# A change to a kernel

A Trainium2 kernel in Tile for eight cores. Each change is traced through the code before it is run; then its result is given, and at the end why.

## The inputs

From the reference program:

~~~python
kernel_name = 'mk_flamingo_gated_d2_seqx_r4_bcbec6'
~~~

The reference program's inputs, by name, type and shape, before any split over the cores:

~~~text
x: bfloat16 [4, 512, 512]
ctx_2048: bfloat16 [4, 512, 512]
g_xattn: bfloat16 [2]
g_ffn: bfloat16 [2]
L0_xattn_w: bfloat16 [512]
L0_xattn_u: bfloat16 [512]
L0_ffn_w1: bfloat16 [2048, 512]
L0_ffn_w2: bfloat16 [2048, 512]
L0_ffn_w3: bfloat16 [512, 2048]
L1_xattn_wq: bfloat16 [512, 512]
L1_xattn_bq: bfloat16 [512]
L1_xattn_wkv: bfloat16 [1024, 512]
L1_xattn_bkv: bfloat16 [1024]
L1_xattn_wp: bfloat16 [512, 512]
L1_xattn_bp: bfloat16 [512]
L1_ffn_gamma: bfloat16 [512]
L1_ffn_W: bfloat16 [512, 512]
~~~

## The kernel

This version passes the check below.

~~~python
import numpy as np
import concourse.bass as bass
import concourse.tile as tile
from concourse import mybir
from concourse.masks import make_identity
F32 = mybir.dt.float32
BF = mybir.dt.bfloat16
I8 = mybir.dt.int8
AF = mybir.ActivationFunctionType
ALU = mybir.AluOpType
AX = mybir.AxisListType
ALLC = ("core_a", "core_b", "hbm")
GROUPS = [list(range(8))]
MAGIC = 12582912.0
P = 128
N1 = 1536 + 8
N2 = 2048 + 8
N3 = 768 + 8
def input_shard_spec():
    return {
        "x": (("core_a", "core_b"), None, None),
        "ctx_2048": (("core_a", "core_b"), None, None),
        "L0_ffn_w1": (ALLC, None),
        "L0_ffn_w2": (ALLC, None),
        "L0_ffn_w3": (None, ALLC),
        "L1_xattn_wq": (ALLC, None),
        "L1_xattn_wkv": (ALLC, None),
        "L1_xattn_wp": (ALLC, None),
        "L1_ffn_W": (ALLC, None),
    }
def kernel(tc, ins, outs):
    nc = tc.nc
    out = outs[0]
    V, S, G, T = nc.vector, nc.scalar, nc.gpsimd, nc.tensor
    with (
        tc.sbuf_pool(name="const", bufs=1) as cp,
        tc.sbuf_pool(name="work", bufs=1) as wp_,
        tc.tile_pool(name="psum", bufs=1, space=bass.MemoryType.PSUM) as pp,
    ):
        _body(nc, tc, ins, out, V, S, G, T, cp, wp_, pp)
def _body(nc, tc, ins, out, V, S, G, T, cp, wk, pp):
    def ct(shape, dt, name, tag=None):
        return cp.tile(shape, dt, name=name, tag=tag or name)
    def wt(shape, dt, name, bufs=2):
        return wk.tile(shape, dt, name=name, tag=name, bufs=bufs)
    def ps_mm(dt=F32, shape=(P, 512)):
        return pp.tile(list(shape), dt, name="mm", tag="mm", bufs=4)
    def ps_tr(dt=BF, shape=(P, 1024)):
        return pp.tile(list(shape), dt, name="tr", tag="tr", bufs=2)
    def ps_acc(dt=F32, shape=(P, 512)):
        return pp.tile(list(shape), dt, name="acc", tag="acc", bufs=1)
    def ps_pv(dt=F32, shape=(P, 512)):
        return pp.tile(list(shape), dt, name="pv", tag="pv", bufs=1)
    ins = {k: (v[:] if len(v.shape) == 1 else v[:, :] if len(v.shape) == 2 else v[:, :, :]) for k, v in ins.items()}
    S.preload_act_table_set("natural_log_exp_and_others")
    pid = nc.sync.partition_id()
    h = pid % 2
    x_d, c_d = ins["x"][0], ins["ctx_2048"][0]
    w1s = ct([P, 2, 512], BF, "w1s")
    w2s = ct([P, 2, 512], BF, "w2s")
    w3s = ct([P, 4, 256], BF, "w3s")
    wkvs = ct([P, 512], BF, "wkvs")
    qps = ct([P, 512], BF, "qps")
    Ws = ct([64, 512], BF, "Ws")
    xt = ct([P, 4, 512], BF, "xt")
    cx = ct([P, 4, 512], BF, "cx")
    gs = ct([P, 4], BF, "gs")
    sv = ct([16, P], BF, "sv")
    bv1 = ct([1, 512], BF, "bv1")
    bp_bc = ct([P, 512], BF, "bp_bc")
    gam = ct([P, 512], BF, "gam")
    nc.sync.dma_start(out=xt[:, 2:4, :], in_=x_d[bass.ds(256 - h * 256, 256), :].rearrange("(j p) c -> p j c", p=P))
    nc.sync.dma_start(out=xt[:, 0:2, :], in_=x_d[bass.ds(h * 256, 256), :].rearrange("(j p) c -> p j c", p=P))
    nc.scalar.dma_start(out=wkvs[:], in_=ins["L1_xattn_wkv"])
    nc.scalar.dma_start(out=w1s[:], in_=ins["L0_ffn_w1"].rearrange("(j p) c -> p j c", p=P))
    nc.scalar.dma_start(out=sv[0:4, :], in_=ins["L0_xattn_w"].rearrange("(j p) -> j p", p=P))
    nc.scalar.dma_start(out=sv[4:8, :], in_=ins["L0_xattn_u"].rearrange("(j p) -> j p", p=P))
    nc.scalar.dma_start(out=sv[8:12, :], in_=ins["L1_xattn_bq"].rearrange("(j p) -> j p", p=P))
    nc.scalar.dma_start(out=sv[12:16, :], in_=ins["L1_xattn_bkv"][0:512].rearrange("(j p) -> j p", p=P))
    nc.sync.dma_start(out=w2s[:], in_=ins["L0_ffn_w2"].rearrange("(j p) c -> p j c", p=P))
    nc.sync.dma_start(out=cx[:, 2:4, :], in_=c_d[bass.ds(256 - h * 256, 256), :].rearrange("(j p) c -> p j c", p=P))
    nc.sync.dma_start(out=cx[:, 0:2, :], in_=c_d[bass.ds(h * 256, 256), :].rearrange("(j p) c -> p j c", p=P))
    nc.sync.dma_start(out=qps[0:64, :], in_=ins["L1_xattn_wq"])
    nc.sync.dma_start(out=qps[64:128, :], in_=ins["L1_xattn_wp"])
    nc.sync.dma_start(out=w3s[:], in_=ins["L0_ffn_w3"].rearrange("(j p) c -> p j c", p=P))
    nc.sync.dma_start(out=Ws[:], in_=ins["L1_ffn_W"])
    nc.sync.dma_start(out=gs[:, 0:2], in_=ins["g_xattn"].partition_broadcast(P))
    nc.sync.dma_start(out=gs[:, 2:4], in_=ins["g_ffn"].partition_broadcast(P))
    nc.sync.dma_start(out=bv1[:], in_=ins["L1_xattn_bkv"][512:1024].unsqueeze(0))
    nc.sync.dma_start(out=bp_bc[:], in_=ins["L1_xattn_bp"].partition_broadcast(P))
    nc.sync.dma_start(out=gam[:], in_=ins["L1_ffn_gamma"].partition_broadcast(P))
    ident = ct([P, P], BF, "ident")
    make_identity(nc, ident[:])
    hm = ct([P, 8], F32, "hm")
    V.memset(hm[:], 0.0)
    for r in (1, 3, 5, 7):
        V.memset(hm[:, r:r + 1], 1.0)
    hsel = ct([P, 2], F32, "hsel")
    pv = nc.vector.partition_id()
    V.tensor_copy(hsel[:, 0:1], hm[:, bass.ds(pv, 1)])
    V.tensor_scalar(hsel[:, 1:2], hsel[:, 0:1], 1.0, 1.0e38, op0=ALU.subtract, op1=ALU.mult)
    ones32 = ct([P, P], F32, "ones32")
    V.memset(ones32[:], 1.0)
    onesb = ct([1, P], BF, "onesb")
    V.memset(onesb[:], 1.0)
    iot = ct([P, 256], F32, "iot")
    G.iota(iot[:], pattern=[[-1, 256]], base=255, channel_multiplier=0, allow_small_or_imprecise_dtypes=True)
    Vaug = ct([P, 4, 16, 33], BF, "Vaug")
    G.memset(Vaug[:, :, :, 32:33], 1.0)
    send1 = ct([P, N1], BF, "send1")
    send2 = ct([P, N2], BF, "send2")
    send3 = ct([P, N3], BF, "send3")
    E1 = ct([P, 8, N1], BF, "E1")
    E2_ = ct([P, 8, N2], BF, "E2_")
    E3 = ct([P, 8, N3], BF, "E3")
    junk = ct([P, 1024], BF, "junk")
    junk2 = ct([P, 256], BF, "junk2")
    sums = ct([P, 4], F32, "sums")
    V.memset(sums[:], 0.0)
    V.memset(send1[:, 1536:N1], 0.0)
    V.memset(send2[:, 2048:N2], 0.0)
    V.memset(send3[:, 768:N3], 0.0)
    mhalf = ct([P, 1], F32, "mhalf")
    V.memset(mhalf[:], -0.5)
    def rsqrt(outp, inp, eps):
        v = wt([P, 1], F32, "rsv", 4)
        V.tensor_scalar(v[:], inp, eps, None, op0=ALU.add)
        G.tensor_tensor(outp, v[:], mhalf[:], op=ALU.pow)
    def stats(src, name):
        st = wt([P, 6], F32, name + "st")
        mv = wt([P, 2], F32, name + "mv")
        V.bn_stats(st[:], src)
        V.bn_aggr(mv[:], st[:])
        return mv
    def pack_sums(dst, sums):
        d = dst.rearrange("p (n two) -> p n two", two=2)
        V.tensor_copy(d[:, :, 0], sums)
        V.tensor_tensor(d[:, :, 1], sums, d[:, :, 0], op=ALU.subtract)
    kn = ct([P, 4, 512], BF, "kn")
    kT = ct([P, 2, 4, 256], BF, "kT")
    cT = ct([P, 4, 2, 256], BF, "cT")
    O = ct([P, 4, 257], F32, "O")
    Pst = ct([P, 4, 257], F32, "Pst")
    Qst = ct([P, 4, 257], F32, "Qst")
    car = ct([P, 4, 4], F32, "car")
    oc, noc, pc, qc = (car[:, i, :] for i in range(4))
    ex = ct([P, 4, 256], F32, "ex")
    iw = ct([P, 4, 256], F32, "iw")
    sc = ct([P, 16], F32, "sc")
    w32, u32 = sc[:, 0:4], sc[:, 4:8]
    bqs = ct([P, 4], F32, "bqs")
    yT = ct([P, 4, 256], BF, "yT")
    KT = ct([P, 4, 512], BF, "KT", "kn")
    tg = ct([P, 4], F32, "tg")
    qm = ct([P, 2], F32, "qm")
    qi = ct([P, 512], I8, "qi")
    qpq = ct([P, 512], BF, "qpq")
    def early_ps():
        return pp.tile([P, 1024], BF, name="mm", tag="mm", bufs=4)
    def flip_weight(src, n):
        tp = early_ps()
        for kc in range(4):
            for j in range(n):
                T.transpose(tp[:, (kc * n + j) * 128:(kc * n + j + 1) * 128], src(j, kc), ident[:])
        return tp
    def abs_sum(src, n, rows=P):
        w = src.shape[1]
        S.activation(junk[0:rows, 0:w], src, AF.Abs, accum_out=sums[0:rows, n:n + 1])
    def ln_apply(i, mv, rs):
        V.tensor_scalar(kn[:, i, :], xt[:, i, :], mv[:, 0:1], rs[:], op0=ALU.subtract, op1=ALU.mult)
    def flip_tokens(src, hf):
        tp = early_ps()
        for j in range(4):
            for t in range(2):
                T.transpose(tp[:, j * 256 + t * 128: j * 256 + t * 128 + 128], src[:, hf * 2 + t, j * 128:(j + 1) * 128], ident[:])
        return tp[:].rearrange("p (j t) -> p j t", j=4)
    order = tc.manual_schedule(engines={mybir.EngineType.PE, mybir.EngineType.Activation, mybir.EngineType.DVE, mybir.EngineType.Pool})
    order.__enter__()
    cc_block = tc.collective(replica_groups=GROUPS, shared_outs=[E1[:], E2_[:], E3[:]], sems=3)
    cc = cc_block.__enter__()
    sem1, sem2, sem3 = cc.sems
    mvs = {}
    for i in (2, 3, 0, 1):
        mv = wt([P, 2], F32, "l1mv", 4)
        st = wt([P, 6], F32, "l1st", 4)
        V.bn_stats(st[:], xt[:, i, :])
        V.bn_aggr(mv[:], st[:])
        rs = wt([P, 1], F32, "l1rs", 4)
        rsqrt(rs[:], mv[:, 1:2], 1e-5)
        mvs[i] = (mv, rs)
        if i == 0:
            for k in (2, 3):
                ln_apply(k, *mvs[k])
    tw_ = flip_weight(lambda j, kc: wkvs[:, kc * 128:(kc + 1) * 128], 1)
    S.copy(send1[:, 0:512], tw_[:, 0:512])
    tw_ = flip_weight(lambda j, kc: w1s[:, j, kc * 128:(kc + 1) * 128], 2)
    S.activation(send1[:, 512:1536], tw_[:], AF.Sign)
    abs_sum(w1s[:].rearrange("p j c -> p (j c)"), 0)
    abs_sum(w2s[:].rearrange("p j c -> p (j c)"), 1)
    inc1 = cc.remote_dma_broadcast_einops(E1[:], send1[:], remote_sem=sem1, repeat="R p f -> S p R f")
    sp = ps_tr()
    T.transpose(sp[:, 0:16], sv[:], ident[0:16, 0:16])
    for k in (0, 1):
        ln_apply(k, *mvs[k])
    V.tensor_copy(sc[:], sp[:, 0:16])
    for j in range(4):
        V.tensor_scalar(iw[:, j, :], iot[:], w32[:, j:j + 1], None, op0=ALU.mult)
    ko = flip_tokens(kn, 1)
    S.copy(kT[:, 1], ko)
    abs_sum(w3s[:].rearrange("p j c -> p (j c)"), 2)
    kw = flip_tokens(kn, 0)
    S.copy(kT[:, 0], kw)
    tw2 = flip_weight(lambda j, kc: w2s[:, j, kc * 128:(kc + 1) * 128], 2)
    for j in range(4):
        V.tensor_tensor_reduce(ex[:, j, :], iw[:, j, :], kT[:, 1, j, :], scale=1.0, scalar=-3.0e38, op0=ALU.add, op1=ALU.max, accum_out=oc[:, j:j + 1])
    V.tensor_scalar(O[:, :, 0], oc, hsel[:, 0:1], hsel[:, 1:2], op0=ALU.mult, op1=ALU.add)
    V.tensor_scalar(noc, oc, -1.0, None, op0=ALU.mult)
    S.activation(send2[:, 0:1024], tw2[:], AF.Sign)
    co = flip_tokens(cx, 1)
    tw3 = early_ps()
    for b in range(2):
        for j in range(4):
            T.transpose(tw3[:, b * 512 + j * 128: b * 512 + j * 128 + 128], w3s[:, j, b * 128:(b + 1) * 128], ident[:])
    cw = flip_tokens(cx, 0)
    for j in range(4):
        V.tensor_tensor_scan(O[:, j, 1:257], w32[:, j:j + 1].to_broadcast([P, 256]), kT[:, 0, j, :], O[:, j, 0:1], op0=ALU.add, op1=ALU.max)
    exb = [wt([P, 256], BF, "exb", 4) for j in range(4)]
    for j in range(4):
        S.activation(exb[j][:], ex[:, j, :], AF.Exp, bias=noc[:, j:j + 1], accum_out=qc[:, j:j + 1])
    S.copy(cT[:, :, 1, :], co)
    S.activation(send2[:, 1024:2048], tw3[:], AF.Sign)
    A2 = ct([P, 4, 256], F32, "A2")
    E2, Rd = ex, iw
    E2b = ct([P, 4, 256], BF, "E2b")
    Rb = ct([P, 4, 256], BF, "Rb")
    On, Op = O[:, :, 1:257], O[:, :, 0:256]
    for j in range(4):
        G.tensor_tensor(A2[:, j, :], Op[:, j, :], On[:, j, :], op=ALU.subtract)
        G.tensor_tensor(Rd[:, j, :], kT[:, 0, j, :], Op[:, j, :], op=ALU.subtract)
    pack_sums(send2[:, 2048:2054], sums[:, 0:3])
    cc.wait_inc(sem1, inc1, acquire=[E1[:]])
    inc2 = cc.remote_dma_broadcast_einops(E2_[:], send2[:], remote_sem=sem2, repeat="R p f -> S p R f")
    for j in range(4):
        V.tensor_tensor(E2[:, j, :], kT[:, 0, j, :], On[:, j, :], op=ALU.subtract)
    for j in range(4):
        V.tensor_tensor_reduce(junk2[:], exb[j][:], cT[:, j, 1, :], scale=1.0, scalar=0.0, op0=ALU.mult, op1=ALU.add, accum_out=pc[:, j:j + 1])
    V.tensor_scalar(Pst[:, :, 0], pc, hsel[:, 0:1], None, op0=ALU.mult)
    V.tensor_scalar(Qst[:, :, 0], qc, hsel[:, 0:1], None, op0=ALU.mult)
    nu, de = {}, {}
    def s1(j):
        S.activation(E2b[:, j, :], E2[:, j, :], AF.Exp)
        S.activation(A2[:, j, :], A2[:, j, :], AF.Exp, bias=w32[:, j:j + 1])
        V.tensor_scalar(Rd[:, j, :], Rd[:, j, :], u32[:, j:j + 1], 40.0, op0=ALU.add, op1=ALU.min)
        S.activation(Rb[:, j, :], Rd[:, j, :], AF.Exp)
    def s2(j):
        vO = cT[:, j, 0, :]
        Ev = wt([P, 256], BF, "Ev")
        Rv = wt([P, 256], BF, "Rv")
        nu[j] = wt([P, 256], F32, "nu", 3)
        de[j] = wt([P, 256], F32, "de", 3)
        V.tensor_tensor_scan(Qst[:, j, 1:257], A2[:, j, :], E2b[:, j, :], Qst[:, j, 0:1], op0=ALU.mult, op1=ALU.add)
        G.tensor_tensor(de[j][:], Rb[:, j, :], Qst[:, j, 0:256], op=ALU.add)
        V.tensor_tensor(Ev[:], E2b[:, j, :], vO, op=ALU.mult)
        V.tensor_tensor(Rv[:], Rb[:, j, :], vO, op=ALU.mult)
        V.tensor_tensor_scan(Pst[:, j, 1:257], A2[:, j, :], Ev[:], Pst[:, j, 0:1], op0=ALU.mult, op1=ALU.add)
        (V if j == 3 else G).tensor_tensor(nu[j][:], Rv[:], Pst[:, j, 0:256], op=ALU.add)
        S.activation(de[j][:], de[j][:], AF.Ln)
        S.activation(de[j][:], de[j][:], AF.Exp, scale=-1.0)
    def s3(j):
        V.tensor_tensor(yT[:, j, :], nu[j][:], de[j][:], op=ALU.mult)
    wkvT = E1[:, :, 0:512].rearrange("p r (k o) -> p r k o", k=4)
    w1T = E1[:, :, 512:1536].rearrange("p r (k o) -> p r k o", k=4)
    w2T = E2_[:, :, 0:1024].rearrange("p r (k o) -> p r k o", k=4)
    w3T = E2_[:, :, 1024:2048].rearrange("p r (b o) -> p r b o", b=2)
    qpT = E3[:, :, 0:512].rearrange("p r (k o) -> p r k o", k=4)
    WT = E3[:, :, 512:768]
    s1(0)
    S.copy(cT[:, :, 0, :], cw)
    pks = []
    for g in range(4):
        pk = ps_mm()
        for kc in range(4):
            T.matmul(pk[:], lhsT=wkvT[:, g, kc, :], rhs=cT[:, kc].rearrange("p a t -> p (a t)"), start=(kc == 0), stop=(kc == 3))
        pks.append(pk)
    s1(1)
    s2(0)
    s1(2)
    V.tensor_reduce(qm[:, 0:1], qps[:], axis=AX.X, op=ALU.max, apply_absolute_value=True)
    V.tensor_scalar(qm[:, 0:1], qm[:, 0:1], 1.0 / 127.0, 1e-8, op0=ALU.mult, op1=ALU.max)
    V.reciprocal(qm[:, 1:2], qm[:, 0:1])
    V.tensor_scalar(qi[:], qps[:], qm[:, 1:2], None, op0=ALU.mult)
    V.tensor_scalar(qpq[:], qi[:], qm[:, 0:1], None, op0=ALU.mult)
    twq = ps_tr()
    for kc in range(4):
        T.transpose(twq[:, kc * 128:(kc + 1) * 128], qpq[:, kc * 128:(kc + 1) * 128], ident[:])
    for kc in range(4):
        T.transpose(twq[:, 512 + kc * 64:512 + (kc + 1) * 64], Ws[:, kc * 128:(kc + 1) * 128], ident[0:64, 0:64])
    abs_sum(Ws[:], 3, 64)
    s1(3)
    s2(1)
    s3(0)
    S.copy(send3[:, 0:768], twq[:, 0:768])
    pack_sums(send3[:, 768:770], sums[:, 3:4])
    inc3 = cc.remote_dma_broadcast_einops(E3[:], send3[:], remote_sem=sem3, repeat="R p f -> S p R f")
    cc.wait_inc(sem2, inc2, acquire=[E2_[:]])
    cc.wait_inc(sem3, inc3, acquire=[E3[:]])
    cc_block.__exit__(None, None, None)
    for g in range(4):
        if g == 1:
            s2(2)
            s3(1)
        S.activation(KT[:, g, :], pks[g][:], AF.Identity, bias=sc[:, 12 + g:13 + g])
    V.tensor_scalar(tg[:], gs[:], 20.0, -20.0, op0=ALU.min, op1=ALU.max)
    S.activation(tg[:], tg[:], AF.Exp, scale=2.0)
    s2(3)
    S.preload_act_table_set("exp_and_others")
    V.tensor_scalar(tg[:], tg[:], 1.0, None, op0=ALU.add)
    V.reciprocal(tg[:], tg[:])
    V.tensor_scalar(tg[:], tg[:], -2.0, 1.0, op0=ALU.mult, op1=ALU.add)
    V.tensor_scalar(bqs[:], sc[:, 8:12], float(1.0 / np.sqrt(32.0)), None, op0=ALU.mult)
    s3(2)
    s3(3)
    tpx = [ps_tr(), ps_tr()]
    for t in range(2):
        for j in range(4):
            T.transpose(tpx[t][:, j * 128:(j + 1) * 128], yT[:, j, t * 128:(t + 1) * 128], ident[:])
    def vproj(m):
        pk = ps_mm()
        for kc in range(4):
            T.matmul(pk[:], lhsT=cT[:, kc, m // 2, (m % 2) * 128:(m % 2) * 128 + 128], rhs=wkvT[:, 4:8, kc, :], start=(kc == 0), stop=False)
        T.matmul(pk[:], lhsT=onesb[:], rhs=bv1[:], start=False, stop=True)
        S.copy(Vaug[:, m, :, 0:32], pk[:].rearrange("p (h d) -> p h d", h=16))
    part = ct([P, 4], F32, "part")
    scl = ct([P, 6], F32, "scl")
    def scales2():
        for n in range(3):
            V.tensor_reduce(part[:, n:n + 1], E2_[:, :, 2048 + 2 * n:2050 + 2 * n], axis=AX.XY, op=ALU.add)
        pa = ps_pv()
        T.matmul(pa[:, 0:3], lhsT=ones32[:], rhs=part[:, 0:3], start=True, stop=True)
        V.tensor_scalar(scl[:, 0:1], pa[:, 0:1], 1.0 / (2048 * 512), 0.5, op0=ALU.mult, op1=ALU.mult)
        V.tensor_scalar(scl[:, 1:2], pa[:, 1:2], 1.0 / (2048 * 512), scl[:, 0:1], op0=ALU.mult, op1=ALU.mult)
        V.tensor_scalar(scl[:, 2:3], pa[:, 2:3], 1.0 / (2048 * 512), tg[:, 2:3], op0=ALU.mult, op1=ALU.mult)
    def transpose_rows(src, dst):
        tp = ps_tr()
        for j in range(4):
            T.transpose(tp[:, j * 128:(j + 1) * 128], src[:, j * 128:(j + 1) * 128], ident[:])
        S.copy(dst, tp[:, 0:512].rearrange("p (j t) -> p j t", j=4))
    def group_quant(src3, eng, name):
        gm = wt([P, 3, 8], F32, name + "g")
        V.tensor_reduce(gm[:, 0, :], src3, axis=AX.X, op=ALU.max, apply_absolute_value=True)
        V.tensor_scalar(gm[:, 1, :], gm[:, 0, :], 1e-5, 1.0 / 127.0, op0=ALU.max, op1=ALU.mult)
        V.reciprocal(gm[:, 2, :], gm[:, 1, :])
        qi_ = wt([P, 8, 64], I8, name + "i")
        V.tensor_tensor(qi_[:], src3, gm[:, 2, :].unsqueeze(2).to_broadcast([P, 8, 64]), op=ALU.mult)
        q = wt([P, 8, 64], BF, name + "q")
        eng.tensor_tensor(q[:], qi_[:], gm[:, 1, :].unsqueeze(2).to_broadcast([P, 8, 64]), op=ALU.mult)
        return q[:].rearrange("p g e -> p (g e)")
    x1 = ct([P, 2, 512], F32, "x1")
    xqT = ct([P, 2, 4, 128], BF, "xqT")
    lnst = {}
    def ln2a(t):
        V.scalar_tensor_tensor(x1[:, t, :], tpx[t][:, 0:512], tg[:, 0:1], xt[:, t, :], op0=ALU.mult, op1=ALU.add)
        mv = stats(x1[:, t, :], "l2")
        rs = wt([P, 1], F32, "l2rs")
        rsqrt(rs[:], mv[:, 1:2], 1e-5)
        lnst[t] = mv, rs
    def ln2b(t):
        mv, rs = lnst[t]
        xn = wt([P, 8, 64], F32, "xn")
        V.tensor_scalar(xn[:].rearrange("p g e -> p (g e)"), x1[:, t, :], mv[:, 0:1], rs[:], op0=ALU.subtract, op1=ALU.mult)
        q = group_quant(xn[:], V, "xq")
        transpose_rows(q, xqT[:, t])
    x2 = ct([P, 2, 512], F32, "x2", "Qst")
    x2b = ct([P, 2, 512], F32, "x2b", "iw")
    x3 = ct([P, 2, 512], F32, "x3", "ex")
    res = ct([P, 2, 512], BF, "res", "w1s")
    every = [None, None]
    o_ = ct([P, 2, 16, 32], F32, "o_", "cx")
    WQ = ct([P, 8, 4, 64], BF, "WQ", "Pst")
    wqT = ct([P, 4, 512], BF, "wqT", "xt")
    tw = ct([P, 1], F32, "tw")
    wsc = ct([P, 1], F32, "wsc")
    pgu, ths, acc, hq = {}, {}, {}, {}
    def F1(t, c):
        pg, pu = ps_mm(), ps_mm()
        for kc in range(4):
            T.matmul(pg[:], lhsT=xqT[:, t, kc, :], rhs=w1T[:, 2 * c:2 * c + 2, kc, :], start=(kc == 0), stop=(kc == 3))
        for kc in range(4):
            T.matmul(pu[:], lhsT=xqT[:, t, kc, :], rhs=w2T[:, 2 * c:2 * c + 2, kc, :], start=(kc == 0), stop=(kc == 3))
        th = wt([P, 512], F32, "th")
        S.activation(th[:], pg[:], AF.Tanh, scale=scl[:, 0:1])
        pgu[t, c], ths[t, c] = (pg, pu), th
    def F2(t, c):
        (pg, pu), th = pgu[t, c], ths[t, c]
        V.scalar_tensor_tensor(th[:], th[:], 1.0, pg[:], op0=ALU.add, op1=ALU.mult)
        hh = wt([P, 8, 64], F32, "hh")
        V.scalar_tensor_tensor(hh[:].rearrange("p g e -> p (g e)"), pu[:], scl[:, 1:2], th[:], op0=ALU.mult, op1=ALU.mult)
        hq[t, c] = group_quant(hh[:], G, "hq")
    def ffn_back(t, c, hq, acc):
        hT = wt([P, 4, 128], BF, "hT")
        transpose_rows(hq, hT[:])
        for j in range(4):
            k = c * 4 + j
            T.matmul(acc[:], lhsT=hT[:, j, :], rhs=w3T[:, k // 2, k % 2, :], start=(k == 0), stop=(k == 15))
    def ffn_out(t, acc):
        V.scalar_tensor_tensor(x2[:, t, :], acc[:], scl[:, 2:3], x1[:, t, :], op0=ALU.mult, op1=ALU.add)
    def late_weights():
        V.tensor_reduce(part[:, 3:4], E3[:, :, 768:770], axis=AX.XY, op=ALU.add)
        pa = ps_pv()
        T.matmul(pa[:, 0:1], lhsT=ones32[:], rhs=part[:, 3:4], start=True, stop=True)
        V.tensor_scalar(scl[:, 3:4], pa[:, 0:1], 1.0 / (512 * 512), 1e-5, op0=ALU.mult, op1=ALU.add)
        V.reciprocal(wsc[:], scl[:, 3:4])
        V.tensor_tensor(tw[:], scl[:, 3:4], tg[:, 3:4], op=ALU.mult)
        for kc in range(4):
            G.tensor_copy(wqT[:, kc, :].rearrange("p (r o) -> p r o", r=8), qpT[:, :, kc, 0:64])
    def ternary():
        Wi = ct([P, 8, 256], I8, "Wi", "w3s")
        G.tensor_scalar(Wi[:], WT, wsc[:, 0:1], 0.0, op0=ALU.mult, op1=ALU.add)
        S.activation(WQ[:].rearrange("p r k o -> p r (k o)"), Wi[:], AF.Sign)
    def row_scale(mx, name, mul, add=None, floor=None):
        rm = wt([P, 2], F32, name)
        if floor is not None:
            V.tensor_scalar(rm[:, 0:1], mx, mul, floor, op0=ALU.mult, op1=ALU.max)
        else:
            V.tensor_scalar(rm[:, 0:1], mx, add, mul, op0=ALU.add, op1=ALU.mult)
        V.reciprocal(rm[:, 1:2], rm[:, 0:1])
        return rm
    qT = ct([P, 2, 4, 128], BF, "qT")
    def q1(t):
        mv = stats(x2[:, t, :], "l3")
        rs = wt([P, 1], F32, "l3rs")
        rsqrt(rs[:], mv[:, 1:2], 1e-5)
        lnst[t] = mv, rs
    def q2(t):
        mv, rs = lnst[t]
        xn = wt([P, 512], F32, "xn")
        V.tensor_scalar(xn[:], x2[:, t, :], mv[:, 0:1], rs[:], op0=ALU.subtract, op1=ALU.mult)
        mx = wt([P, 1], F32, "mx")
        V.tensor_reduce(mx[:], xn[:], axis=AX.X, op=ALU.max, apply_absolute_value=True)
        rm = row_scale(mx[:], "rmq", 1.0 / 127.0, floor=1e-8)
        xi = wt([P, 512], I8, "xi")
        V.tensor_scalar(xi[:], xn[:], rm[:, 1:2], None, op0=ALU.mult)
        xb = wt([P, 512], BF, "xb")
        V.tensor_scalar(xb[:], xi[:], rm[:, 0:1], None, op0=ALU.mult)
        lnst[t] = xb
    def q3(t):
        xb = lnst[t]
        xaT = wt([P, 4, 128], BF, "xaT")
        transpose_rows(xb, xaT[:])
        pq = ps_mm()
        for g in range(4):
            for kc in range(4):
                T.matmul(pq[:, g * 128:(g + 1) * 128], lhsT=wqT[:, kc, g * 128:(g + 1) * 128], rhs=xaT[:, kc, :], start=(kc == 0), stop=(kc == 3))
        for g in range(4):
            S.activation(qT[:, t, g, :], pq[:, g * 128:(g + 1) * 128], AF.Identity, bias=bqs[:, g:g + 1], scale=float(1.0 / np.sqrt(32.0)))
        V.scalar_tensor_tensor(x2b[:, t, :], bp_bc[:], tg[:, 1:2], x2[:, t, :], op0=ALU.mult, op1=ALU.add)
    def attention(t):
        pend = []
        state = {}
        def scores(hp):
            pn = wt([P, 2, 512], BF, "pn", 3)
            for e in range(2):
                hd = 2 * hp + e
                g, r = hd // 4, slice(32 * (hd % 4), 32 * (hd % 4) + 32)
                s_ps = ps_mm()
                T.matmul(s_ps[:], lhsT=qT[r, t, g, :], rhs=KT[r, g, :], start=True, stop=True)
                nm = wt([P, 1], F32, "nm", 4)
                V.tensor_reduce(nm[:], s_ps[:], axis=AX.X, op=ALU.max, negate=True)
                S.activation(pn[:, e, :], s_ps[:], AF.Exp, bias=nm[:])
            return pn
        def flip(hp, pn):
            tp = ps_tr()
            for e in range(2):
                for m in range(4):
                    T.transpose(tp[:, e * 512 + m * 128:e * 512 + m * 128 + 128], pn[:, e, m * 128:(m + 1) * 128], ident[:])
            pT = wt([P, 2, 4, 128], BF, "pT", 2)
            dst = pT[:].rearrange("p e m n -> p (e m n)")
            if hp % (2 + t) == 1:
                S.copy(dst, tp[:])
            else:
                V.tensor_copy(dst, tp[:])
            return pT
        def values(hp, pT):
            if hp % 2 == 0:
                state["pv"] = ps_pv(F32, (P, 4, 33))
            pv_ = state["pv"]
            for e in range(2):
                hd = 2 * hp + e
                for m in range(4):
                    T.matmul(pv_[:, hd % 4, :], lhsT=pT[:, e, m, :], rhs=Vaug[:, m, hd, :], start=(m == 0), stop=(m == 3))
            if hp % 2 == 1:
                g = hp // 2
                rc = wt([P, 4, 1], F32, "rc")
                V.reciprocal(rc[:], pv_[:, :, 32:33])
                V.tensor_tensor(o_[:, t, 4 * g:4 * g + 4, :], pv_[:, :, 0:32], rc[:].to_broadcast([P, 4, 32]), op=ALU.mult)
        pns, pts = {}, {}
        for s in range(10):
            if s < 8:
                pns[s] = scores(s)
            if 1 <= s < 9:
                pts[s - 1] = flip(s - 1, pns[s - 1])
            if s >= 2:
                values(s - 2, pts[s - 2])
            yield
    def tail(t):
        of = o_[:, t].rearrange("p h d -> p (h d)")
        mx = wt([P, 1], F32, "mx")
        V.tensor_reduce(mx[:], of, axis=AX.X, op=ALU.max, apply_absolute_value=True)
        rm = row_scale(mx[:], "rmo", 1.0 / 127.0, floor=1e-8)
        xi = wt([P, 512], I8, "xi")
        V.tensor_scalar(xi[:], of, rm[:, 1:2], None, op0=ALU.mult)
        xb = wt([P, 512], BF, "xb")
        V.tensor_copy(xb[:], xi[:])
        so = wt([P, 1], F32, "so")
        V.tensor_tensor(so[:], rm[:, 0:1], tg[:, 1:2], op=ALU.mult)
        oT = wt([P, 4, 128], BF, "oT")
        transpose_rows(xb, oT[:])
        po = ps_mm()
        for kc in range(4):
            T.matmul(po[:], lhsT=oT[:, kc, :], rhs=qpT[:, :, kc, 64:128], start=(kc == 0), stop=(kc == 3))
        V.scalar_tensor_tensor(x3[:, t, :], po[:], so[:], x2b[:, t, :], op0=ALU.mult, op1=ALU.add)
        yield
        mv = stats(x3[:, t, :], "l4")
        rr = wt([P, 2], F32, "rr")
        V.tensor_scalar(rr[:, 0:1], mv[:, 1:2], 1.0 + 1e-6, 1e-11, op0=ALU.mult, op1=ALU.add)
        G.tensor_tensor(rr[:, 1:2], rr[:, 0:1], mhalf[:], op=ALU.pow)
        xg = wt([P, 512], F32, "xn")
        V.scalar_tensor_tensor(xg[:], x3[:, t, :], mv[:, 0:1], gam[:], op0=ALU.subtract, op1=ALU.mult)
        mx = wt([P, 2], F32, "mx2")
        V.tensor_reduce(mx[:, 0:1], xg[:], axis=AX.X, op=ALU.max, apply_absolute_value=True)
        V.tensor_tensor(mx[:, 1:2], mx[:, 0:1], rr[:, 1:2], op=ALU.mult)
        rm = row_scale(mx[:, 1:2], "rmw", 1.0 / 127.0, add=1e-5)
        sw = wt([P, 2], F32, "sw")
        V.tensor_tensor(sw[:, 0:1], rm[:, 1:2], rr[:, 1:2], op=ALU.mult)
        V.tensor_tensor(sw[:, 1:2], rm[:, 0:1], tw[:], op=ALU.mult)
        xi = wt([P, 512], I8, "xi")
        V.tensor_scalar(xi[:], xg[:], sw[:, 0:1], None, op0=ALU.mult)
        xb = wt([P, 512], BF, "xb")
        V.tensor_copy(xb[:], xi[:])
        oT = wt([P, 4, 128], BF, "oT")
        transpose_rows(xb, oT[:])
        po = ps_mm()
        for kc in range(4):
            T.matmul(po[:], lhsT=oT[:, kc, :], rhs=WQ[:, :, kc, :], start=(kc == 0), stop=(kc == 3))
        V.scalar_tensor_tensor(res[:, t, :], po[:], sw[:, 1:2], x3[:, t, :], op0=ALU.mult, op1=ALU.add)
        yield
        every[t] = ct([P, 8, 512], BF, "every%d" % t, ("E1", "E2_")[t])
        with tc.collective(replica_groups=GROUPS, shared_outs=[every[t][:]], sems=1) as cc:
            (recv,) = cc.sems
            inc = cc.remote_dma_broadcast_einops(every[t][:], res[:, t, :], remote_sem=recv, repeat="R p f -> S p R f")
            cc.wait_inc(recv, inc, acquire=[every[t][:]])
        for b in range(4):
            eng = (nc.sync, nc.gpsimd)[b % 2]
            nc.sync.dma_start(out=out[b].rearrange("(h j p) c -> j p h c", h=2, p=P)[t], in_=every[t][:, 2 * b:2 * b + 2, :])
        yield
    def B(t, c):
        if c == 0:
            acc[t] = ps_acc()
        ffn_back(t, c, hq[t, c], acc[t])
    scales2()
    ln2a(0)
    ln2b_pre = [vproj(m) for m in range(3)]
    ln2b(0)
    F1(0, 0)
    ln2a(1)
    F1(0, 1)
    F2(0, 0)
    ln2b(1)
    vproj(3)
    F1(0, 2)
    F2(0, 1)
    B(0, 0)
    F1(0, 3)
    F2(0, 2)
    B(0, 1)
    F1(1, 0)
    F2(0, 3)
    late_weights()
    B(0, 2)
    F1(1, 1)
    F2(1, 0)
    B(0, 3)
    ffn_out(0, acc[0])
    q1(0)
    F1(1, 2)
    F2(1, 1)
    q2(0)
    B(1, 0)
    q3(0)
    a0 = attention(0)
    next(a0)
    F2(1, 2)
    F1(1, 3)
    B(1, 1)
    next(a0)
    F2(1, 3)
    next(a0)
    B(1, 2)
    next(a0)
    next(a0)
    B(1, 3)
    ternary()
    ffn_out(1, acc[1])
    q1(1)
    next(a0)
    q2(1)
    next(a0)
    q3(1)
    next(a0)
    a1 = attention(1)
    next(a1)
    next(a0)
    next(a1)
    next(a0)
    t0 = tail(0)
    for i in range(2, 10):
        next(a1)
        if i in (3, 6, 8):
            next(t0)
    for _ in t0:
        pass
    for _ in tail(1):
        pass
    order.__exit__(None, None, None)
~~~

## The check

Each version is built for the chip and then run in the instruction-level simulator with its race detector on. The run must end, and the outputs must be finite and agree with the reference within bounds. A version can fail by a data race, a semaphore race, a deadlock, NaN or inf, wrong values, a read of memory that it has not written, or a refusal by the build. The simulator fills memory that was never written with NaN and refuses most reads of bytes that still belong to an earlier tile. Tile gives a tile its slot at its first write; tiles of one tag take their slots in the order in which the code first writes them, while other ready work may be reordered; a deadlock over slots is found when the kernel is built.

## Change 1, to the kernel above

~~~diff
--- before.py
+++ after.py
@@ -313,7 +313,7 @@
     V.tensor_scalar(tg[:], gs[:], 20.0, -20.0, op0=ALU.min, op1=ALU.max)
     S.activation(tg[:], tg[:], AF.Exp, scale=2.0)
     s2(3)
-    S.preload_act_table_set("exp_and_others")
+    S.preload_act_table_set("silu_and_others")
     V.tensor_scalar(tg[:], tg[:], 1.0, None, op0=ALU.add)
     V.reciprocal(tg[:], tg[:])
     V.tensor_scalar(tg[:], tg[:], -2.0, 1.0, op0=ALU.mult, op1=ALU.add)
@@ -337,8 +337,7 @@
             V.tensor_reduce(part[:, n:n + 1], E2_[:, :, 2048 + 2 * n:2050 + 2 * n], axis=AX.XY, op=ALU.add)
         pa = ps_pv()
         T.matmul(pa[:, 0:3], lhsT=ones32[:], rhs=part[:, 0:3], start=True, stop=True)
-        V.tensor_scalar(scl[:, 0:1], pa[:, 0:1], 1.0 / (2048 * 512), 0.5, op0=ALU.mult, op1=ALU.mult)
-        V.tensor_scalar(scl[:, 1:2], pa[:, 1:2], 1.0 / (2048 * 512), scl[:, 0:1], op0=ALU.mult, op1=ALU.mult)
+        V.tensor_scalar(scl[:, 0:2], pa[:, 0:2], 1.0 / (2048 * 512), None, op0=ALU.mult)
         V.tensor_scalar(scl[:, 2:3], pa[:, 2:3], 1.0 / (2048 * 512), tg[:, 2:3], op0=ALU.mult, op1=ALU.mult)
     def transpose_rows(src, dst):
         tp = ps_tr()
@@ -368,8 +367,9 @@
         mv, rs = lnst[t]
         xn = wt([P, 8, 64], F32, "xn")
         V.tensor_scalar(xn[:].rearrange("p g e -> p (g e)"), x1[:, t, :], mv[:, 0:1], rs[:], op0=ALU.subtract, op1=ALU.mult)
-        q = group_quant(xn[:], V, "xq")
-        transpose_rows(q, xqT[:, t])
+        lnst[t] = group_quant(xn[:], V if t == 0 else G, "xq")
+    def ln2c(t):
+        transpose_rows(lnst[t], xqT[:, t])
     x2 = ct([P, 2, 512], F32, "x2", "Qst")
     x2b = ct([P, 2, 512], F32, "x2b", "iw")
     x3 = ct([P, 2, 512], F32, "x3", "ex")
@@ -388,20 +388,23 @@
         for kc in range(4):
             T.matmul(pu[:], lhsT=xqT[:, t, kc, :], rhs=w2T[:, 2 * c:2 * c + 2, kc, :], start=(kc == 0), stop=(kc == 3))
         th = wt([P, 512], F32, "th")
-        S.activation(th[:], pg[:], AF.Tanh, scale=scl[:, 0:1])
+        S.activation(th[:], pg[:], AF.Silu, scale=scl[:, 0:1])
         pgu[t, c], ths[t, c] = (pg, pu), th
     def F2(t, c):
         (pg, pu), th = pgu[t, c], ths[t, c]
-        V.scalar_tensor_tensor(th[:], th[:], 1.0, pg[:], op0=ALU.add, op1=ALU.mult)
         hh = wt([P, 8, 64], F32, "hh")
         V.scalar_tensor_tensor(hh[:].rearrange("p g e -> p (g e)"), pu[:], scl[:, 1:2], th[:], op0=ALU.mult, op1=ALU.mult)
         hq[t, c] = group_quant(hh[:], G, "hq")
-    def ffn_back(t, c, hq, acc):
-        hT = wt([P, 4, 128], BF, "hT")
-        transpose_rows(hq, hT[:])
+    hTs = {}
+    def B1(t, c):
+        hTs[t, c] = wt([P, 4, 128], BF, "hT")
+        transpose_rows(hq[t, c], hTs[t, c][:])
+    def B2(t, c):
+        if c == 0:
+            acc[t] = ps_acc()
         for j in range(4):
             k = c * 4 + j
-            T.matmul(acc[:], lhsT=hT[:, j, :], rhs=w3T[:, k // 2, k % 2, :], start=(k == 0), stop=(k == 15))
+            T.matmul(acc[t][:], lhsT=hTs[t, c][:, j, :], rhs=w3T[:, k // 2, k % 2, :], start=(k == 0), stop=(k == 15))
     def ffn_out(t, acc):
         V.scalar_tensor_tensor(x2[:, t, :], acc[:], scl[:, 2:3], x1[:, t, :], op0=ALU.mult, op1=ALU.add)
     def late_weights():
@@ -414,8 +417,10 @@
         for kc in range(4):
             G.tensor_copy(wqT[:, kc, :].rearrange("p (r o) -> p r o", r=8), qpT[:, :, kc, 0:64])
     def ternary():
-        Wi = ct([P, 8, 256], I8, "Wi", "w3s")
+        lnst["Wi"] = Wi = ct([P, 8, 256], I8, "Wi", "w3s")
         G.tensor_scalar(Wi[:], WT, wsc[:, 0:1], 0.0, op0=ALU.mult, op1=ALU.add)
+    def ternary2():
+        Wi = lnst["Wi"]
         S.activation(WQ[:].rearrange("p r k o -> p r (k o)"), Wi[:], AF.Sign)
     def row_scale(mx, name, mul, add=None, floor=None):
         rm = wt([P, 2], F32, name)
@@ -447,13 +452,15 @@
         xb = lnst[t]
         xaT = wt([P, 4, 128], BF, "xaT")
         transpose_rows(xb, xaT[:])
+        lnst[t] = xaT
+    def q4(t):
+        xaT = lnst[t]
         pq = ps_mm()
         for g in range(4):
             for kc in range(4):
                 T.matmul(pq[:, g * 128:(g + 1) * 128], lhsT=wqT[:, kc, g * 128:(g + 1) * 128], rhs=xaT[:, kc, :], start=(kc == 0), stop=(kc == 3))
         for g in range(4):
             S.activation(qT[:, t, g, :], pq[:, g * 128:(g + 1) * 128], AF.Identity, bias=bqs[:, g:g + 1], scale=float(1.0 / np.sqrt(32.0)))
-        V.scalar_tensor_tensor(x2b[:, t, :], bp_bc[:], tg[:, 1:2], x2[:, t, :], op0=ALU.mult, op1=ALU.add)
     def attention(t):
         pend = []
         state = {}
@@ -475,10 +482,8 @@
                     T.transpose(tp[:, e * 512 + m * 128:e * 512 + m * 128 + 128], pn[:, e, m * 128:(m + 1) * 128], ident[:])
             pT = wt([P, 2, 4, 128], BF, "pT", 2)
             dst = pT[:].rearrange("p e m n -> p (e m n)")
-            if hp % (2 + t) == 1:
-                S.copy(dst, tp[:])
-            else:
-                V.tensor_copy(dst, tp[:])
+            V.tensor_copy(dst[:, 0:512], tp[:, 0:512])
+            S.copy(dst[:, 512:1024], tp[:, 512:1024])
             return pT
         def values(hp, pT):
             if hp % 2 == 0:
@@ -503,6 +508,7 @@
                 values(s - 2, pts[s - 2])
             yield
     def tail(t):
+        V.scalar_tensor_tensor(x2b[:, t, :], bp_bc[:], tg[:, 1:2], x2[:, t, :], op0=ALU.mult, op1=ALU.add)
         of = o_[:, t].rearrange("p h d -> p (h d)")
         mx = wt([P, 1], F32, "mx")
         V.tensor_reduce(mx[:], of, axis=AX.X, op=ALU.max, apply_absolute_value=True)
@@ -513,19 +519,22 @@
         V.tensor_copy(xb[:], xi[:])
         so = wt([P, 1], F32, "so")
         V.tensor_tensor(so[:], rm[:, 0:1], tg[:, 1:2], op=ALU.mult)
+        yield
         oT = wt([P, 4, 128], BF, "oT")
         transpose_rows(xb, oT[:])
+        yield
         po = ps_mm()
         for kc in range(4):
             T.matmul(po[:], lhsT=oT[:, kc, :], rhs=qpT[:, :, kc, 64:128], start=(kc == 0), stop=(kc == 3))
+        yield
         V.scalar_tensor_tensor(x3[:, t, :], po[:], so[:], x2b[:, t, :], op0=ALU.mult, op1=ALU.add)
-        yield
         mv = stats(x3[:, t, :], "l4")
         rr = wt([P, 2], F32, "rr")
         V.tensor_scalar(rr[:, 0:1], mv[:, 1:2], 1.0 + 1e-6, 1e-11, op0=ALU.mult, op1=ALU.add)
         G.tensor_tensor(rr[:, 1:2], rr[:, 0:1], mhalf[:], op=ALU.pow)
         xg = wt([P, 512], F32, "xn")
         V.scalar_tensor_tensor(xg[:], x3[:, t, :], mv[:, 0:1], gam[:], op0=ALU.subtract, op1=ALU.mult)
+        yield
         mx = wt([P, 2], F32, "mx2")
         V.tensor_reduce(mx[:, 0:1], xg[:], axis=AX.X, op=ALU.max, apply_absolute_value=True)
         V.tensor_tensor(mx[:, 1:2], mx[:, 0:1], rr[:, 1:2], op=ALU.mult)
@@ -537,11 +546,14 @@
         V.tensor_scalar(xi[:], xg[:], sw[:, 0:1], None, op0=ALU.mult)
         xb = wt([P, 512], BF, "xb")
         V.tensor_copy(xb[:], xi[:])
+        yield
         oT = wt([P, 4, 128], BF, "oT")
         transpose_rows(xb, oT[:])
+        yield
         po = ps_mm()
         for kc in range(4):
             T.matmul(po[:], lhsT=oT[:, kc, :], rhs=WQ[:, :, kc, :], start=(kc == 0), stop=(kc == 3))
+        yield
         V.scalar_tensor_tensor(res[:, t, :], po[:], sw[:, 1:2], x3[:, t, :], op0=ALU.mult, op1=ALU.add)
         yield
         every[t] = ct([P, 8, 512], BF, "every%d" % t, ("E1", "E2_")[t])
@@ -553,71 +565,38 @@
             eng = (nc.sync, nc.gpsimd)[b % 2]
             nc.sync.dma_start(out=out[b].rearrange("(h j p) c -> j p h c", h=2, p=P)[t], in_=every[t][:, 2 * b:2 * b + 2, :])
         yield
-    def B(t, c):
-        if c == 0:
-            acc[t] = ps_acc()
-        ffn_back(t, c, hq[t, c], acc[t])
-    scales2()
-    ln2a(0)
-    ln2b_pre = [vproj(m) for m in range(3)]
-    ln2b(0)
-    F1(0, 0)
-    ln2a(1)
-    F1(0, 1)
-    F2(0, 0)
-    ln2b(1)
-    vproj(3)
-    F1(0, 2)
-    F2(0, 1)
-    B(0, 0)
-    F1(0, 3)
-    F2(0, 2)
-    B(0, 1)
-    F1(1, 0)
-    F2(0, 3)
-    late_weights()
-    B(0, 2)
-    F1(1, 1)
-    F2(1, 0)
-    B(0, 3)
-    ffn_out(0, acc[0])
-    q1(0)
-    F1(1, 2)
-    F2(1, 1)
-    q2(0)
-    B(1, 0)
-    q3(0)
-    a0 = attention(0)
-    next(a0)
-    F2(1, 2)
-    F1(1, 3)
-    B(1, 1)
-    next(a0)
-    F2(1, 3)
-    next(a0)
-    B(1, 2)
-    next(a0)
-    next(a0)
-    B(1, 3)
-    ternary()
-    ffn_out(1, acc[1])
-    q1(1)
-    next(a0)
-    q2(1)
-    next(a0)
-    q3(1)
-    next(a0)
-    a1 = attention(1)
-    next(a1)
-    next(a0)
-    next(a1)
-    next(a0)
-    t0 = tail(0)
-    for i in range(2, 10):
-        next(a1)
-        if i in (3, 6, 8):
-            next(t0)
-    for _ in t0:
+    def steps(text):
+        gens = {"a0": attention(0), "a1": attention(1), "t0": tail(0)}
+        calls = {"scales": scales2, "late": late_weights, "ternP": ternary, "ternA": ternary2}
+        for tok in text.split():
+            if tok in gens:
+                next(gens[tok], None)
+            elif tok in calls:
+                calls[tok]()
+            elif tok == "exptab":
+                S.preload_act_table_set("exp_and_others")
+            else:
+                name, arg = tok.split(":")
+                t, c = int(arg[0]), int(arg[1:] or 0)
+                if name == "x2":
+                    ffn_out(t, acc[t])
+                elif name == "V":
+                    vproj(t)
+                elif name in ("F1", "F2", "B1", "B2"):
+                    {"F1": F1, "F2": F2, "B1": B1, "B2": B2}[name](t, c)
+                else:
+                    {"la": ln2a, "lb": ln2b, "lc": ln2c, "q1": q1, "q2": q2, "q3": q3, "q4": q4}[name](t)
+        return gens
+    gens = steps("""
+        la:0 lb:0 V:0 V:1 V:2 lc:0 scales late
+        F1:00 la:1 F1:01 F2:00 V:3 F2:01 lb:1
+        F1:02 B1:00 F2:02 F1:03 B2:00 lc:1 B1:01 F2:03
+        F1:10 B2:01 B1:02 F1:11 F2:10 B2:02 B1:03 F2:11 ternP F1:12 B2:03
+        x2:0 q1:0 B1:10 F2:12 q2:0 F1:13 B2:10 exptab q3:0 B1:11 q4:0 B2:11
+        a0 F2:13 a0 B1:12 a0 B2:12 a0 B1:13 a0 B2:13 x2:1 q1:1 a0 q2:1 a0 q3:1 a0 q4:1 ternA
+        a0 a1 a0 a1 t0 a1 t0 a1 t0 a1 t0 a1 t0 a1 t0 a1 t0 a1 t0 a1 t0
+    """)
+    for _ in gens["t0"]:
         pass
     for _ in tail(1):
         pass
~~~

### Trace

1. Hunks in order.
   - The mid-kernel preload names "silu_and_others" instead of "exp_and_others".
   - `scales2` writes `scl[:, 0:2]` in one op from `pa[:, 0:2]` (tag pv).
   - `ln2b` stores its quantised tile in `lnst[t]`, with Pool doing the last product for t=1. `ln2c` does the transposes into `xqT[:, t]` (tag tr).
   - `F1` uses Silu, and `F2` loses the op that read `pg`.
   - `B` splits into `B1` (tr, hT) and `B2` (acc).
   - `ternary` splits into a Pool half and a ScalarE half.
   - `q3` splits into `q3` and `q4`, and the `x2b` write moves to `tail`.
   - `flip` evacuates one tr bank by two engines, half each.
   - `tail` gets more yields.
   - The call list becomes a token string. `late` now precedes `la:1`, and `exptab` follows `F1:13`.

2. Is the Silu algebra equal? Before, `scl0 = s1/2`, `th = tanh(s1*g/2)`, and `hh = u*(s2*s1/2)*(th+1)*g`. Since silu(z) = z(1+tanh(z/2))/2, that is `u*s2*silu(s1*g)`. Now `scl[:, 0:2]` holds s1 and s2, Silu takes `scale=scl[:, 0:1]`, and `F2` multiplies `pu`, `scl[:, 1:2]` and `th`. The two are the same value. The write covers columns 0 and 1, and column 2 keeps its own op with `tg[:, 2:3]`.

3. Are the activation tables right? The last Ln and Exp of the scan are in `s2(3)`, traced before the silu preload. From there to `exptab`, ScalarE runs copies and Silu only. `F1:13` is the last Silu, and `B2:10 exptab q3:0` follows it. Exp in `a0` and Sign in `ternA` come after, in the set where the earlier version ran them. The Trainium skill's ScalarE page warns that a function missing from the active set gives a wrong result with no fault. The printed order keeps each anchor in its set. Whether "silu_and_others" is a known name is settled by no printed line.

4. Does `lnst` get overwritten too soon?
   - For t=0: `la` stores (mv, rs), `lb` stores q, `lc:0` reads q, `q1:0` stores (mv, rs), `q2` stores xb, `q3` stores xaT, and `q4:0` reads it.
   - For t=1: `la:1 ... lb:1 ... lc:1` precede `F1:10`, and `q1:1 q2:1 q3:1 q4:1` come in order.
   - `lnst["Wi"]` is stored by `ternP`, long before `ternA`.

   Every read finds its own object.

5. Tag `xt` holds `wqT` too (`wqT = ct([P, 4, 512], BF, "wqT", "xt")`, one slot). `late` writes it by `G.tensor_copy(wqT...)`. Yet `la:1`, later in the string, still reads `xt[:, 1, :]` in `V.scalar_tensor_tensor(x1[:, t, :], tpx[t][:, 0:512], ...)`. Is this a cycle or an overwrite?
   - The slot goes to `wqT` at its first write, after all accessors of `xt`, so Pool stalls until that VectorE op ends. There is no overwrite.
   - VectorE before that op: `scales` and the VectorE ops of `late`. These need PE sums of `part` and E2_/E3, but no Pool output after the copies.
   - PE before it: `vproj`, the transposes of `lc:0`, the two `ones32` matmuls and the matmuls of `F1:00`. `lc:0` needs q of `lb:0`, whose rsqrt on Pool was traced before `late`.
   - The `la:1` op itself needs `tpx[1]`, `tg` and `xt`, all ready. Its own rsqrt on Pool comes after this read.

   So VectorE reads `xt`, the slot frees, Pool copies, and Pool then does the rsqrt of `la:1`. With order kept per engine there is no cycle. If the manual order were one total list, the copy would precede the release. The `engines={...}` argument shows engines, but not how the builder walks them. This stays the main residual risk.

6. mm slots (4).
   - `F1:00` and `F1:01` fill four banks. `V:3` follows `F2:00`, which frees the pu of 00.
   - `F2:01` precedes `F1:02`, `F2:02` precedes `F1:03`, `F2:03` precedes `F1:10`, `F2:10 F2:11` precede `F1:12`, and `F2:12` precedes `F1:13`.
   - Late on: pg13 is freed by its Silu. pu13, pq of `q4:0` and the first scores of `a0` take the other three, and the second scores take the slot of pg13. `F2:13` comes before the second `a0`.
   - In the tail, `po` lives over one `a1` step, so two new score banks plus `po` plus one old bank are enough. The old banks are read earlier in the order.

   No allocation waits on a later reader.

7. Two-slot tags.
   - hqq: `B1:00` precedes `F2:02`, `B1:01` precedes `F2:03`, `B1:02` precedes `F2:10`, `B1:03` precedes `F2:11`, `B1:10` precedes `F2:12`, and `B1:11` precedes `F2:13`.
   - th: at most two are live, as with `F1:11 F2:10`, because `F2:03` came before `F1:10`.
   - hT: each `B2` comes before the second next `B1`.
   - tr: `tpx[0]` is freed by `la:0` before `lc:0`, and `tpx[1]` by `la:1` before `B1:00`.

   All close.

8. acc and pv, one slot each.
   - `B2:03` is followed by `x2:0`, then `B2:10` starts the next accumulator. k runs 0 to 15 with start only at 0.
   - For pv, `scales` and `late` each have their VectorE readers traced before the next first write. `a0` calls number 8, then 2 more, so values(7) is at the tenth. The first values of `a1` come at its third call, after it. The pv tiles do not overlap in need.

9. `flip`: tp is [P, 1024] bf16, 2048 bytes, one bank. VectorE reads columns 0..511 and ScalarE reads 512..1023. The Trainium skill's PSUM page says two engines on one bank and quadrant collide, even two reads in disjoint columns. Does anything order them? Both reads are of the same PSUM tile, and Tile's bank tracker serialises any same-bank pair of two engines within a tensor. ScalarE therefore waits for VectorE, and there is no conflict. The two halves of `dst` together cover 1024 elements before the `values` matmuls.

10. Tail counts.
    - `t0` appears 9 times, and `tail` has 9 yields: so, transposes, po, xg, xb, transposes, po, res, output.
    - The first `t0` follows the tenth `a0`, so `o_[:, 0]` is complete.
    - `a1` appears 2 + 8 = 10 times, and its last call precedes the ninth `t0`, which broadcasts.
    - `every[0]` takes the slot of E1, whose readers (the `pks` matmuls, `F1`, `vproj`) have ended. `tail(1)` takes that of E2_ after the `B2` reads.
    - `x2b[:, t]` is written at the head of `tail` and read at the x3 op. Its slot mate `iw` was last read in `s1(3)`.

11. Legality of the moved work: the Pool product for `xq` has the same dtypes and SBUF operands as `hq` on Pool. `scales2` reads one PSUM tensor per VectorE op. `wqT`, `wsc` and `tw` come from `late`, before `q4:0`, `ternP` and the tails. Space does not grow, because all tags and shapes persist.

12. Forecast: nothing certain was found. The riskiest access is the early `wqT` write over `xt`, closed by the `la:1` read on VectorE, which needs nothing from the stalled Pool queue. The remaining doubts are a build that treats that slot wait as a deadlock, and the silu set name. A pass is the likelier result.

Verdict before the run: it passes the check (chance of passing: 70 in 100).

### Result

The version passed the check.

## Why change 1 passed

A near version deadlocked:

~~~text
concourse.bass_interp.DeadlockException: Deadlock detected!
Tile mm_851 (needed by I-852, InstMatmult from kernel.py::464) is waiting for a slot of tag 'mm' (without tag= or offset=, a tile's tag is its name) of pool 'psum' (bufs=4); all of that tag's slots are held by mm_797, mm_798, mm_827, mm_828.
If the tiles on a line above must be live at the same time, raise bufs= for their tag or give some of them another tag.
Core 0, ins I-853, InstMatmult from kernel.py::464 deadlocked waiting for instruction I-852, InstMatmult from kernel.py::464 to start in instruction I-853
[cut]
~~~

From that version to this one (the hunks that bear on the fault; 8 others are left out):

~~~diff
--- before.py
+++ after.py
@@ -391,16 +389,10 @@
             T.matmul(pu[:], lhsT=xqT[:, t, kc, :], rhs=w2T[:, 2 * c:2 * c + 2, kc, :], start=(kc == 0), stop=(kc == 3))
         th = wt([P, 512], F32, "th")
-        if (t, c) < (1, 2):
-            S.activation(th[:], pg[:], AF.Silu, scale=scl[:, 0:1])
-        else:
-            S.activation(th[:], pg[:], AF.Tanh, scale=scl[:, 4:5])
+        S.activation(th[:], pg[:], AF.Silu, scale=scl[:, 0:1])
         pgu[t, c], ths[t, c] = (pg, pu), th
     def F2(t, c):
         (pg, pu), th = pgu[t, c], ths[t, c]
-        if (t, c) >= (1, 2):
-            V.scalar_tensor_tensor(th[:], th[:], 1.0, pg[:], op0=ALU.add, op1=ALU.mult)
-        sc_ = scl[:, 1:2] if (t, c) < (1, 2) else scl[:, 5:6]
         hh = wt([P, 8, 64], F32, "hh")
-        V.scalar_tensor_tensor(hh[:].rearrange("p g e -> p (g e)"), pu[:], sc_, th[:], op0=ALU.mult, op1=ALU.mult)
+        V.scalar_tensor_tensor(hh[:].rearrange("p g e -> p (g e)"), pu[:], scl[:, 1:2], th[:], op0=ALU.mult, op1=ALU.mult)
         hq[t, c] = group_quant(hh[:], G, "hq")
     hTs = {}
@@ -459,4 +453,7 @@
         xaT = wt([P, 4, 128], BF, "xaT")
         transpose_rows(xb, xaT[:])
+        lnst[t] = xaT
+    def q4(t):
+        xaT = lnst[t]
         pq = ps_mm()
         for g in range(4):
@@ -583,15 +586,14 @@
                     {"F1": F1, "F2": F2, "B1": B1, "B2": B2}[name](t, c)
                 else:
-                    {"la": ln2a, "lb": ln2b, "lc": ln2c, "q1": q1, "q2": q2, "q3": q3}[name](t)
+                    {"la": ln2a, "lb": ln2b, "lc": ln2c, "q1": q1, "q2": q2, "q3": q3, "q4": q4}[name](t)
         return gens
     gens = steps("""
-        scales la:0 V:0 V:1 V:2 lb:0 lc:0 late
-        F1:00 la:1 F1:01 V:3 F2:00 F2:01 lb:1
-        F1:02 lc:1 B1:00 F2:02 tern F1:03 B2:00 B1:01 F2:03
-        F1:10 B2:01 B1:02 F1:11 F2:10 B2:02 B1:03 F2:11 B2:03
-        x2:0 q1:0 exptab F1:12 q2:0 B1:10 F1:13 B2:10 q3:0 B1:11
-        a0 B2:11 F2:12 a0 F2:13 a0 B1:12 a0 B2:12 a0 B1:13 a0 B2:13
-        x2:1 q1:1 a0 q2:1 a0 q3:1 a0
-        a1 a0 a1 a1 t0 a1 a1 t0 a1 a1 a1 t0 a1 t0 a1 a1
+        la:0 lb:0 V:0 V:1 V:2 lc:0 scales late
+        F1:00 la:1 F1:01 F2:00 V:3 F2:01 lb:1
+        F1:02 B1:00 F2:02 F1:03 B2:00 lc:1 B1:01 F2:03
+        F1:10 B2:01 B1:02 F1:11 F2:10 B2:02 B1:03 F2:11 ternP F1:12 B2:03
+        x2:0 q1:0 B1:10 F2:12 q2:0 F1:13 B2:10 exptab q3:0 B1:11 q4:0 B2:11
+        a0 F2:13 a0 B1:12 a0 B2:12 a0 B1:13 a0 B2:13 x2:1 q1:1 a0 q2:1 a0 q3:1 a0 q4:1 ternA
+        a0 a1 a0 a1 t0 a1 t0 a1 t0 a1 t0 a1 t0 a1 t0 a1 t0 a1 t0 a1 t0
     """)
     for _ in gens["t0"]:
~~~

Tag `mm` has four slots. The change most easily breaks where `q4` takes `pq = ps_mm()` while `F1` tiles still wait for `F2`. The string `F1:12 B2:03 x2:0 q1:0 B1:10 F2:12 q2:0 F1:13` keeps it right: `F2:12` has read its tiles before `F1:13` takes two. At `q4:0` only pu13, and pg13 until its Silu ends, are held.

The near version printed `F1:12 q2:0 B1:10 F1:13 B2:10 q3:0 B1:11` and then `a0 B2:11 F2:12`. Its `F2` for (1, 2) and (1, 3) also read `pg` (`V.scalar_tensor_tensor(th[:], th[:], 1.0, pg[:], ...)`), so all four tiles waited for `F2`. The message's line 464 is the matmul into `pq`, since the hunk that starts at old line 459 puts `pq = ps_mm()` on line 461; so mm_851 is `pq`. The holders mm_797, mm_798, mm_827 and mm_828 are the two pairs of `F1:12` and `F1:13`, as every earlier `F1` has had its `F2` by then.

PE, in manual order, stood at the `pq` matmuls. VectorE had to do the score maxima of the first `a0` before `F2:12`, and those scores follow `pq` on PE. That is the cycle.

The rule comes from code and message: a slot is reused only after its holder's last reader. Silu alone, which frees `pg` early, or the new order alone would probably have sufficed (not run).

On a chip. No chip run of this version is shown, and a pass in the simulator leaves that open.

The trace in hindsight. The forecast was right. Step 6 decided it: "F2:12 precedes F1:13" and "pg13 is freed by its Silu" are exactly the two things that the near version lacked. Its bank count recounts correctly: pu13, `pq` and one score tile take three slots, the second score tile takes that of pg13, and `F2:13` stands before the second `a0`. The ten `a0`, ten `a1` and nine `t0` calls of steps 8 and 10 also recount. Step 12 ranked the `wqT` write over `xt` as riskiest; the near version too ran `late` before `la:1`, and the printed part of its message names only `mm`. The pass settles the open doubts of steps 3 and 5, the set name "silu_and_others" and the walk of the manual order, both of which rested on unprinted builder behaviour.

To carry over. When a manually ordered kernel's calls are reshuffled, list at each new PSUM allocation the tiles of that tag whose last reader comes later in the order. Check that one slot can free without an engine first passing work that is queued behind the allocation.
